# A change to a kernel

A Trainium2 kernel in raw Bass. Each change is traced through the code before it is run; then its result is given, and at the end why.

## The inputs

From the reference program:

~~~python
kernel_name = 'mk_lm_tower_d2_tok_ids512_r4_0f3d0c'
~~~

The reference program's inputs, by name, type and shape:

~~~text
x: int32 [4, 512]
L0_tok_emb_table: float32 [16, 89]
L0_tok_proj_w: float32 [528, 39]
L0_tok_proj_b: float32 [39]
L0_attn_W_q: float32 [8, 128, 64]
L0_attn_W_k: float32 [8, 128, 64]
L0_attn_W_v: float32 [8, 128, 64]
L0_attn_W_o: float32 [8, 64, 128]
L0_ffn_router_w: float32 [128, 4]
L0_ffn_router_b: float32 [4]
L0_ffn_enc_w1: float32 [4, 128, 256]
L0_ffn_enc_b1: float32 [4, 256]
L0_ffn_enc_w2: float32 [4, 256, 256]
L0_ffn_enc_b2: float32 [4, 256]
L0_ffn_enc_g: float32 [4, 256]
L0_ffn_enc_beta: float32 [4, 256]
L0_ffn_attn_in_w: float32 [4, 256, 768]
L0_ffn_attn_in_b: float32 [4, 768]
L0_ffn_attn_out_w: float32 [4, 256, 256]
L0_ffn_attn_out_b: float32 [4, 256]
L0_ffn_lstm_wi_f: float32 [4, 256, 1024]
L0_ffn_lstm_wh_f: float32 [4, 256, 1024]
L0_ffn_lstm_b_f: float32 [4, 1024]
L0_ffn_lstm_wi_b: float32 [4, 256, 1024]
L0_ffn_lstm_wh_b: float32 [4, 256, 1024]
L0_ffn_lstm_b_b: float32 [4, 1024]
L0_ffn_sig_w1: float32 [4, 512, 256]
L0_ffn_sig_b1: float32 [4, 256]
L0_ffn_sig_w2: float32 [4, 256, 256]
L0_ffn_sig_b2: float32 [4, 256]
L0_ffn_tan_w1: float32 [4, 512, 256]
L0_ffn_tan_b1: float32 [4, 256]
L0_ffn_tan_w2: float32 [4, 256, 256]
L0_ffn_tan_b2: float32 [4, 256]
L0_ffn_dec_w1: float32 [4, 256, 256]
L0_ffn_dec_b1: float32 [4, 256]
L0_ffn_dec_w2: float32 [4, 256, 128]
L0_ffn_dec_b2: float32 [4, 128]
L0_ffn_dec_g: float32 [4, 128]
L0_ffn_dec_beta: float32 [4, 128]
L1_attn_A_log: float32 [64]
L1_attn_B_mat: float32 [64, 128]
L1_attn_C_mat: float32 [128, 64]
L1_attn_D_vec: float32 [128]
L1_attn_dt_w: float32 [1, 128]
L1_attn_dt_b: float32 [1]
L1_attn_gamma: float32 [128]
L1_attn_beta: float32 [128]
L1_ffn_W1: float32 [128, 128]
L1_ffn_b1: float32 [128]
L1_ffn_W2: float32 [128, 128]
L1_ffn_b2: float32 [128]
~~~

## The kernel

This version passes the check below. Parts that the changes do not touch are left out, as marked.

~~~python
import concourse.bass as bass
from concourse import mybir
from contextlib import ExitStack
import numpy as np
F32 = mybir.dt.float32
BF16 = mybir.dt.bfloat16
F32R = mybir.dt.float32r
I32 = mybir.dt.int32
ALU = mybir.AluOpType
ACT = mybir.ActivationFunctionType
AX = mybir.AxisListType
P = 128
B, S, D = 4, 512, 128
TOK = B * S
TILES = TOK // P
BT = S // P
EPS = 1e-5
VOCAB, D_EMB = 16, 89
# ... lines 19 to 22 left out
BF = B * N_FRAMES
AH, ADK = 8, 64
E, DM, NH, DH = 4, 256, 16, 16
KH = DM // P
G4 = 4 * DM
NST = 64
def columns(*widths):
    at, out = 0, {}
# ... lines 31 to 35 left out
ATT, ATT_W = columns(("aow", KH * DM), ("wi", 2 * KH * G4))
POST, POST_W = columns(("sw1", 2 * KH * DM), ("tw1", 2 * KH * DM), ("sw2", KH * DM), ("tw2", KH * DM),
                       ("dw1", KH * DM), ("dw2", KH * D))
COLS = {n: KH * i for i, n in enumerate(("eb1", "eg", "ebeta", "qb", "kb", "aob", "sb1", "tb1", "sb2", "tb2", "db1"))}
BLOCKS = G4 // P
COLS["lb"] = KH * len(COLS)
COLS_W = COLS["lb"] + 2 * BLOCKS
# ... lines 43 to 61 left out
class Core:
    def __init__(self, nc, ctx):
        self.nc, self.ctx = nc, ctx
        self.bank = [ctx.enter_context(nc.psum_tensor(f"bank{i}", [P, 512], F32)) for i in range(8)]
        self.h = self.sb(ctx, "h", [P, TILES, D])
        self.xn = self.sb(ctx, "xn", [P, TILES, D])
        self.xT = self.sb(ctx, "xT", [P, TOK])
        self.ident = self.sb(ctx, "ident", [P, P])
        self.route = self.sb(ctx, "route", [P, TILES, E])
    def sb(self, ctx, name, shape, dt=F32):
        return ctx.enter_context(self.nc.sbuf_tensor(name, shape, dt))
    def sems(self, tag, names):
        made = [self.stage.enter_context(self.nc.semaphore(f"{tag}_{n}")) for n in names.split()]
        self.made += made
        return made
# ... lines 77 to 81 left out
def embed(core, d):
    nc = core.nc
    half = BF // 2 * VOCAB
    with ExitStack() as ctx:
# ... lines 86 to 100 left out
        bias = core.sb(ctx, "bias", [1, D])
        up = core.sb(ctx, "up", [BF, TOK])
        ones = core.sb(ctx, "ones", [1, P])
        loaded, zeroed, placed, cast, hot, dft_done, squared, summed, mag_ready, enc_done, enc_ready, h_done, h_kept = \
# ... lines 105 to 215 left out
def causal_attention(core, d):
# ... lines 217 to 223 left out
    with ExitStack() as ctx:
# ... lines 225 to 254 left out
        with nc.Block() as block:
# ... lines 256 to 265 left out
            def _(pe):
# ... lines 267 to 278 left out
                def score(u):
# ... lines 280 to 283 left out
                    lo, hi = qt * P, (qt + 1) * P
# ... lines 285 to 294 left out
                def turn(pair, piece):
# ... lines 296 to 306 left out
                    for head in range(2):
                        for kt in range(BT):
# ... lines 309 to 311 left out
                            for qt in range(kt, BT):
                                lo = at + (qt - kt) * P
# ... lines 314 to 316 left out
                def values(pair):
# ... lines 318 to 320 left out
                    for kt in (0, 1, 3, 2):
# ... lines 322 to 328 left out
                        for head in range(2):
                            piece, at = turned_at(head, kt)
# ... lines 331 to 421 left out
            def _(act):
# ... lines 423 to 426 left out
                def exponent(u):
                    pair, qt = divmod(u, BT)
                    for head in range(2):
# ... lines 430 to 432 left out
                        nc.scalar.activation(p[:, pair % 2, head, qt, 0:width(qt)],
                                             bank[SCORE_BANKS[u % 2][head]][:, 0:width(qt)], ACT.Exp,
                                             bias=negmax[:, pair % 2, qt, head:head + 1],
# ... lines 436 to 510 left out
def experts_encode(core, d):
    nc, bank = core.nc, core.bank
    with ExitStack() as ctx:
        steps = E * B
        w = core.sb(ctx, "ew", [P, 2, ENC_W])
        cols = core.sb(ctx, "ecols", [P, 2, COLS_W])
# ... lines 517 to 549 left out
        with nc.Block() as block:
            @block.sync
            def _(sp):
                def load_expert(e):
                    half = e % 2
# ... lines 555 to 655 left out
            def _(dve):
                def norm(b):
                    if b % B == 0:
                        half = b // B % 2
# ... lines 660 to 662 left out
                    for pair in range(2):
                        dve.wait_ge(h2_mm, 2 * b + pair + 1)
                        nc.vector.tensor_tensor(h2[:, b % 2, 2 * pair:2 * pair + 2],
                                                bank[2 + pair][:].rearrange("p (t n) -> p t n", t=2), rows[:, b // B % 2, 0],
                                                ALU.add).then_inc(h2_kept, 1)
# ... lines 668 to 674 left out
                    nc.vector.tensor_scalar(var[:], mv[:, :, 1], EPS, None, ALU.add).then_inc(var_done, 1)
# ... lines 676 to 678 left out
                    for t in range(BT):
                        nc.vector.tensor_scalar(hn[:, b % 2, t], h2[:, b % 2, t], mv[:, t, 0:1], rstd[:, t:t + 1],
                                                ALU.subtract, ALU.mult).then_inc(normed, 1)
# ... lines 682 to 687 left out
                def last_parts(b):
                    for side in (1, 0):
                        dve.wait_ge(part2[side], b + 1)
                        nc.vector.tensor_tensor(parts[:, b % 2, side, 2], rest[:, side], parts[:, b % 2, side, 1],
                                                ALU.subtract).then_inc(part3[side], 1)
                norm(0)
                for b in range(steps):
                    for c in range(KH):
# ... lines 696 to 698 left out
                        nc.vector.tensor_scalar(qk[:, 1, c], bank[6 + c][:], col(b, "kb", c), None,
                                                ALU.add).then_inc(k_kept, 1)
# ... lines 701 to 708 left out
                    for pair in range(2):
                        dve.wait_ge(v_mm, 2 * b + pair + 1)
                        nc.vector.tensor_tensor(
                            vx[:, b % 2, 2 * pair:2 * pair + 2, :, 0:DH].rearrange("p t h r -> p (t h) r"),
                            bank[4 + pair][:].rearrange("p (t r) -> p t r", r=DH),
                            rows[:, b // B % 2, 1].rearrange("p t (h r) -> p (t h) r", r=DH), ALU.add).then_inc(v_kept, 1)
# ... lines 715 to 719 left out
            def _(act):
# ... lines 721 to 742 left out
                for b in range(steps):
# ... lines 744 to 746 left out
                    for k in range(KH):
                        nc.scalar.activation(hT[:, b % 2, k], bank[4 + k][:], ACT.Identity, scale=col(b, "eg", k),
                                             bias=col(b, "ebeta", k)).then_inc(hT_kept, 1)
# ... lines 750 to 756 left out
                    for c in range(KH):
# ... lines 758 to 760 left out
                        nc.scalar.activation(qk[:, 0, c], bank[6 + c][:], ACT.Identity, scale=float(DH) ** -0.5,
                                             bias=qbs[:, b // B % 2, c:c + 1]).then_inc(q_kept, 1)
# ... lines 763 to 767 left out
ZX_STEPS = 16
SLABS = E * B
PARTS = 3
PIECES, PIECE = 2 * (E // 2) * KH, 2 * G4
SHARE = 512
SHARES = PIECES * PIECE // SHARE
SHARES_IN = 3
def experts_attend(core, d):
    nc, bank = core.nc, core.bank
    core.zs_first = core.sb(core.ctx, "lzsfirst", [P, S // ZX_STEPS, BLOCKS, ZX_STEPS])
# ... lines 778 to 790 stand in the diff
        vx = core.sb(ctx, "bvx", [P, 2, BT, NH, DH + 1])
        pT = core.parts[:, 0:RING_END].bitcast(F32).rearrange("p (r t s) -> p r t s", r=RING, t=BT)
# ... lines 793 to 796 left out
        o = core.zx_first[:, 1].rearrange("p g n t -> p (g n t)").rearrange("p (c s) -> p c s", c=4)
        inv = core.sb(ctx, "binv", [P, BT, NH])
# ... lines 799 to 809 stand in the diff
                  "oturned inverted on onturned oTkept amm akept zmm zkept")
        qk_in = core.sems("ba", "qkin0 qkin1")
        vx_in = core.sems("ba", "vxin0 vxin1")
# ... lines 813 to 818 stand in the diff
        SPLIT_AT, SPLIT_SLABS = 12, -(-SHARES // SHARES_IN)
        PRODUCTS_IN_STEP = (1, 2, 1, 2, 1, 2, 1, 2, 1, 2, 1)
        LAST_STEP = HEADS + 6
        LATE_BANKS = (7, 5, 0, 1)
        def products_of(j):
# ... lines 824 to 827 left out
            first = sum(PRODUCTS_IN_STEP[:at])
            return slab, first, first + PRODUCTS_IN_STEP[at]
        def turned_in(j):
            slab = (j - TURN_AT) // NH - 1
            return (slab, (j - TURN_AT) % NH) if 0 <= slab < SLABS - 1 else (slab, -1)
        def product_bank(slab, n):
            return bank[LATE_BANKS[n % len(LATE_BANKS)] if slab == SLABS - 1 else 7]
        def turn_bank(slab, n):
            return bank[(2, 3, 4, 7)[n] if slab == SLABS - 1 else 7]
        def project_bank(slab, n):
            return bank[(4, 7)[n] if slab == SLABS - 1 else 7]
        with nc.Block() as block:
            @block.sync
            def _(sp):
                def load_heads(slab, half):
                    heads = slice(half * NH // 2, (half + 1) * NH // 2)
                    for side, dst in ((0, qp), (1, kp)):
                        for n, pair in enumerate(PAIRS):
                            src = d["qk"][slab, side, pair[side]].rearrange("(h r) n -> r h n", r=DH)
                            sp.dma_start(dst[n * DH:(n + 1) * DH, heads], src[:, heads]).then_inc(qk_in[half], 16)
                def load_values(slab):
                    sp.dma_start(vx[:, slab % 2].rearrange("p t h r -> p (t h r)"), d["vx"][slab]
                                 ).then_inc(vx_in[slab % 2], 16)
                def load_out_weights(e):
# ... lines 852 to 864 stand in the diff
                    first = group * SHARES_IN
                    n = min(SHARES_IN, SHARES - first)
                    sp.dma_start(wh[:, 0:n].rearrange("p n c -> p (n c)"),
                                 d["wh"][:, first * SHARE:(first + n) * SHARE]).then_inc(wh_in, 16)
                def store_shares(group):
# ... lines 870 to 900 stand in the diff
                        load_heads(slab, 1)
                    if slab == SLABS:
                        sp.wait_ge(scored_t, BT * NH * SLABS)
                        load_parts(RING_END, PIECES * PARTS * PIECE)
# ... lines 905 to 915 stand in the diff
                        load_values(slab + 1)
                        sp.wait_ge(scored_t, BT * NH * slab + BT * NH // 2)
# ... lines 918 to 921 left out
                        load_shares(slab)
                    if 0 < slab < SLABS:
# ... lines 924 to 945 stand in the diff
                    h = j % NH
                    if qt == 0 and h % (NH // 2) == 0:
# ... lines 948 to 980 left out
                def turn_values(slab, qt):
                    if qt == 0:
                        pe.wait_ge(o_kept, 4 * (slab + 1))
                        if slab > 0:
                            pe.wait_ge(z_kept, NH * slab)
# ... lines 986 to 1000 left out
                def project(slab, m):
# ... lines 1002 to 1005 left out
                    elif slab < SLABS - 1:
                        pe.wait_ge(a_kept, KH * slab + m)
                    for k in range(KH):
                        at = ATT["aow"] + k * DM + m * P
                        last = nc.tensor.matmul(project_bank(slab, m)[:], w[:, at:at + P], oT[:, k], start=k == 0,
                                                stop=k == KH - 1)
                    last.then_inc(a_mm, 1)
                def product(slab, n, k):
                    way, block = divmod(n, BLOCKS)
                    if k == 0:
                        held = len(LATE_BANKS) if slab == SLABS - 1 else 1
                        if n == 0:
                            pe.wait_ge(a_kept, KH * (slab + 1))
# ... lines 1019 to 1028 stand in the diff
                for j in range(LAST_STEP):
                    slab, at = turned_in(j)
                    made, first, end = products_of(j)
                    if j < HEADS:
                        score(j, 0)
                        score(j, 1)
                    if 2 <= j < HEADS + 2:
# ... lines 1036 to 1039 left out
                    elif at == 2:
# ... lines 1041 to 1079 left out
            def _(dve):
# ... lines 1081 to 1095 left out
                                            inv[:, qt].unsqueeze(2).broadcast_to([P, NH, DH]), ALU.mult).then_inc(on_done, 1)
                def keep_product(slab, n):
                    way, block = divmod(n, BLOCKS)
# ... lines 1099 to 1109 stand in the diff
                for j in range(LAST_STEP + 1):
                    slab, at = turned_in(j)
                    earlier, first_before, end_before = products_of(j - 1)
                    made, first, end = products_of(j)
                    if end_before > first_before + 1:
                        keep_product(earlier, end_before - 1)
                    if at == 1:
                        divide(slab, 0)
                    elif at == 2:
# ... lines 1119 to 1124 stand in the diff
                    if at == 1:
                        divide(slab, 1)
                    elif at == 2:
# ... lines 1128 to 1136 stand in the diff
            def _(pool):
                def split(j):
                    negated = negmax[:, j % NH]
# ... lines 1140 to 1147 left out
                    nc.gpsimd.tensor_tensor(rest[:], negated, parts[0], ALU.subtract).then_inc(rested, 1)
                    pool.wait_ge(rested, j + 1)
                    nc.gpsimd.tensor_copy(parts[1], rest[:]).then_inc(part2, 1)
                    pool.wait_ge(part2, j + 1)
                    nc.gpsimd.tensor_tensor(parts[2], rest[:], parts[1], ALU.subtract).then_inc(part3, 1)
# ... lines 1153 to 1163 stand in the diff
                        nc.gpsimd.tensor_copy(part_of[0], share).then_inc(wh_step, 1)
                    elif phase == 1:
                        nc.gpsimd.tensor_tensor(share, share, part_of[0], ALU.subtract).then_inc(wh_step, 1)
                    elif phase == 2:
# ... lines 1168 to 1175 stand in the diff
                        split_weights(k)
            @block.scalar
            def _(act):
# ... lines 1179 to 1193 left out
                def keep_divided(slab, k):
                    act.wait_ge(on_turned, KH * slab + k + 1)
                    if k == 0 and slab > 0:
                        act.wait_ge(a_mm, KH * slab)
                    nc.scalar.activation(oT[:, k], turn_bank(slab, k)[:], ACT.Copy).then_inc(oT_kept, 1)
                def keep_projected(slab, m):
                    act.wait_ge(a_mm, KH * slab + m + 1)
                    if m == 0 and slab > 0:
# ... lines 1202 to 1209 stand in the diff
                        keep_values((j - 10) // 4)
                    if at == 4:
                        keep_divided(slab, 1)
                    elif at == 5:
                        keep_projected(slab, 1)
                    if 2 <= j < HEADS + 2:
# ... lines 1216 to 1219 left out
                    elif at == 4:
                        keep_projected(slab, 0)
                    if 2 <= j < HEADS + 2:
# ... lines 1223 to 1228 left out
                for m in range(KH):
                    keep_projected(SLABS - 1, m)
# ... lines 1231 to 1236 left out
HS_STEPS = 32
TURN = 2 * HS_STEPS
def recurrence(core, d):
    nc, bank = core.nc, core.bank
    chains = len(CHAINS)
# ... lines 1242 to 1248 stand in the diff
        z = core.sb(ctx, "lz", [P, chains, 4, UNITS])
        gate = core.sb(ctx, "lgate", [P, chains, 3, UNITS])
        gc = core.sb(ctx, "lgc", [P, chains, 2, UNITS])
# ... lines 1252 to 1257 left out
        def part_of_state(x, m):
            at = x * 2 * KH * 4 * ROWS_OF_8 + m * ROWS_OF_8
            return bass.AP(state[:].tensor, at, [[width, P], [4 * ROWS_OF_8, KH], [KH * 4 * ROWS_OF_8 + B, 2], [1, B]])
        def top_of_state(x, m):
            at = 2 * (x * 2 * KH * 4 * ROWS_OF_8 + m * ROWS_OF_8) + 1
            return bass.AP(whole.tensor, at, [[2 * width, P], [8 * ROWS_OF_8, KH], [2 * (KH * 4 * ROWS_OF_8 + B), 2], [2, B]])
        def units(a):
            return a.rearrange("p (k e b) -> p k e b", k=KH, e=2)
        def four(name):
            return core.sems("ls", " ".join(f"{name}{x}" for x in range(chains)))
        (made, turned, paired, summed, gated, multiplied, celled, tanhed, stated, rest1, ready, placed) = (
            four(n) for n in ("made", "turned", "paired", "summed", "gated", "multiplied", "celled", "tanhed", "stated", "rest1",
# ... lines 1270 to 1276 stand in the diff
        mem = core.xT[:].rearrange("p (k s) -> p k s", k=4)
# ... lines 1278 to 1286 stand in the diff
                         hs[:, way, buf].rearrange("p k g t -> p (k g) t")).then_inc(signal, 16)
        def load_first_states(sp, way):
            lo = (0, HS_STEPS)[way]
            sp.wait_ge(hs_out[way][0], 16 * (S // TURN) + 1)
            sp.dma_start(mem[:, 2 * way:2 * way + 2, lo:lo + S - HS_STEPS],
                         d["hs"][way, :, 0, 0, :, lo:lo + S - HS_STEPS].rearrange("k p t -> p k t")
                         ).then_inc(core.mem_first, 16)
        with nc.Block() as block:
# ... lines 1295 to 1311 left out
            def _(dve):
                def turn_products(x, t):
                    dve.wait_ge(made[x], t + 1)
                    nc.vector.transpose(tz[:, x].rearrange("p (n w) -> p n w", w=SLOT)[:, :, 0:32],
                                        bank[x][:, 0:256].rearrange("p (n c) -> p n c", n=BLOCKS)).then_inc(turned[x], 1)
                def sum_pairs(x, t):
# ... lines 1318 to 1320 left out
                    nc.vector.tensor_tensor(half[:, x], rows[:, 1:3], rows[:, 3:5], ALU.add).then_inc(paired[x], 1)
                def sum_halves(x, t):
                    dve.wait_ge(paired[x], t + 1)
                    nc.vector.tensor_tensor(z[:, x].rearrange("p g u -> p (g u)"),
                                            half[:, x, 0].rearrange("p n r -> p (n r)"),
                                            half[:, x, 1].rearrange("p n r -> p (n r)"), ALU.add).then_inc(summed[x], 1)
# ... lines 1327 to 1329 left out
                def cell(x, t):
                    dve.wait_ge(multiplied[x], t + 2)
                    nc.vector.tensor_tensor(gc[:, x, 1], prod[:, x, 0], prod[:, x, 1], ALU.add).then_inc(celled[x], 1)
# ... lines 1333 to 1375 left out
            def _(pool):
                nc.gpsimd.memset(state[:], 0.0).then_inc(zeroed, 1)
                pool.wait_ge(zeroed, 1)
                for x in range(2):
                    pool.sem_inc(ready[x], 1)
                for tile in (gate, gc, tc, prod):
                    nc.gpsimd.memset(tile[:], 0.0).then_inc(zeroed, 1)
                pool.wait_ge(zeroed, 5)
# ... lines 1384 to 1392 left out
                for way in range(2):
                    for buf in range(2):
                        pool.sem_inc(hs_out[way][buf], 1)
# ... lines 1396 to 1401 left out
                def place_input(x, i):
                    way, g = CHAINS[x]
                    at = i % ZX_STEPS if way == 0 else ZX_STEPS - 1 - i % ZX_STEPS
                    rows = tz[:, x].rearrange("p (n w) -> p n w", n=BLOCKS)[:, :, 32:32 + ROWS_OF_8]
                    nc.gpsimd.tensor_copy(rows, zx[i // ZX_STEPS % 2][:, way, 8 * g:8 * g + 8, :, at].rearrange(
                        "p r n -> p n r")).then_inc(placed[x], 1)
                for t in range(S):
# ... lines 1409 to 1415 stand in the diff
                        keep_state(x, (t - 1) % TURN)
                        place_input(x, t)
# ... lines 1418 to 1427 left out
            def _(sp):
# ... lines 1429 to 1432 left out
                def store_and_load(turn, more):
                    for c in range(TURN // ZX_STEPS):
                        for way in range(2):
                            if more or c < 2:
                                both(way, TURN * turn + ZX_STEPS * (c + 1))
                                load_zx(sp, way, TURN // ZX_STEPS * turn + (c + 2), c % 2)
                            if not more and c == 2:
                                load_first_states(sp, way)
                            if c % 2 == 1:
                                both(way, TURN * turn + ZX_STEPS * (c + 1) + 1)
                                store_hs(sp, way, 2 * turn + c // 2, c // 2,
                                         hs_out[way][c // 2] if more or c == 1 else core.hs_last)
                sp.wait_ge(core.z_last, 2 * 16)
                for way in range(2):
# ... lines 1447 to 1452 stand in the diff
                for way in range(2):
# ... lines 1454 to 1459 stand in the diff
    nc, bank = core.nc, core.bank
    STEPS = E * B
    Y_BANK = 2
    HALVES = B // 2
    IN, OWN, OUT = range(3)
    HIGH, LOW = range(2)
    PRODUCTS = ((HIGH, HIGH), (HIGH, LOW), (LOW, HIGH))
    SPLIT_W = POST["dw2"]
    SPLIT = 512
# ... lines 1469 to 1472 left out
    with ExitStack() as ctx:
# ... lines 1474 to 1476 left out
        cols = core.sb(ctx, "ccols", [P, 2, COLS_W])
# ... lines 1478 to 1526 left out
        (tail_in, masked, wide_ready, a_exp, a_ready, dtu_mm, sig_done, dt_done, da_done, dbu_done, scanned, beta_added,
         y2_mm, normed_beside, centred, h2_done, hb_done, mixed1, acted, mixed2, finished, stored) = core.sems(
            "tl", "in masked wide aexp aready dtumm sig dt da dbu scanned betaadded ymm beside centred h2 hb mix1 acted mix2 "
                  "finished stored")
        n_stats, n_mv, n_var, n_std, n_rstd, n_shift, n_normed, n_turned, n_kept = (
            core.sems("tl", f"{n}0 {n}1 {n}2") for n in ("nstats", "nmv", "nvar", "nstd", "nrstd", "nshift", "normed",
                                                         "turned", "kept"))
        (hid_mm, hid_kept, gate_mm, gate_kept, product, d1_mm, d1_kept, y_mm,
         y_kept, weighted, stats_done, mv_done, var_done, std_done, rstd_done, normed, gained, shifted, summed
         ) = core.sems(
            "ea", "hidmm hidkept gatemm gatekept product d1mm d1kept ymm ykept weighted "
                  "stats mv var std rstd normed gained shifted summed")
        (mem_in, mem_high, mem_low, sw_high, sw_low, tw_high, tw_low, rest_high, rest_low, hid_high, hid_low, g_high,
         g_low) = core.sems("ea", "memin memhigh memlow swhigh swlow twhigh twlow resthigh restlow hidhigh hidlow ghigh "
                                  "glow")
        sw_in, tw_in, rest_in = core.sems("ea", "sw tw rest")
        dw2_in, vectors_in = (core.sems("ea", f"{n}0 {n}1") for n in ("dw2", "vec"))
# ... lines 1544 to 1551 left out
        with nc.Block() as block:
            @block.sync
            def _(sp):
# ... lines 1555 to 1566 left out
                def load_weights(e, lo, hi, signal, split, per_expert):
                    sp.wait_ge(split, per_expert * e)
                    sp.dma_start(w[:, lo:hi], d["w_after"][e, :, lo:hi]).then_inc(signal, 16)
# ... lines 1570 to 1601 left out
            def _(pool):
                def rest_of_states(s):
                    for k in range(4):
                        high, low = (mem_parts[:, s % 2, part, k] for part in (HIGH, LOW))
                        pool.wait_ge(mem_high, 4 * s + k + 1)
                        nc.gpsimd.tensor_tensor(low, memT[:, k], high, ALU.subtract).then_inc(mem_low, 1)
                def split_columns(at, high_done, low_done, n):
                    high, low = (parts[:, part, at:at + SPLIT] for part in (HIGH, LOW))
# ... lines 1610 to 1654 left out
            def _(pe):
# ... lines 1656 to 1744 left out
                def steps_and_inputs(b):
                    half = slice(b % 2 * NST, (b % 2 + 1) * NST)
# ... lines 1747 to 1767 left out
                def read_states(b):
                    half = slice(b % 2 * NST, (b % 2 + 1) * NST)
# ... lines 1770 to 1811 left out
            def _(act):
# ... lines 1813 to 1835 left out
                def normalise(b):
                    act.wait_ge(n_shift[OUT], b + 1 if b < BESIDE else b)
                    for t in range(b * BT, (b + 1) * BT):
                        nc.scalar.activation(core.xn[:, t], h2[:, t], ACT.Identity, scale=norm_rstd[:, OUT, t:t + 1],
                                             bias=shift[:, t:t + 1]).then_inc(n_normed[OUT], 1)
# ... lines 1841 to 1850 left out
                for s in range(STEPS):
                    if s % B == 0:
                        act.wait_ge(vectors_in[s // B % 2], 32 * (s // B // 2 + 1))
                    for m in range(4):
                        bias = col(s, ("sb1", "tb1")[m // 2], m % 2)
# ... lines 1856 to 1866 left out
                    for m in range(4):
                        act.wait_ge(gate_mm, 4 * s + m + 1)
                        nc.scalar.activation(gt[:, m], bank[(m + 2) % 4][:], (ACT.Sigmoid, ACT.Tanh)[m // 2],
                                             bias=col(s, ("sb2", "tb2")[m // 2], m % 2)).then_inc(gate_kept, 1)
# ... lines 1871 to 1909 left out
            def _(dve):
# ... lines 1911 to 2017 left out
                def split_first_weights(e):
# ... lines 2019 to 2023 left out
                    for n in range(2):
                        at = POST["sw1"] + n * SPLIT
                        high, low = (parts[:, part, at:at + SPLIT] for part in (HIGH, LOW))
# ... lines 2027 to 2093 left out
                for t in range(BESIDE * BT, (BESIDE + 1) * BT):
                    nc.vector.tensor_scalar(core.xn[:, t], h2[:, t], norm_mv[:, OUT, t, 0:1], norm_rstd[:, OUT, t:t + 1],
                                            ALU.subtract, ALU.mult).then_inc(normed_beside, 1)
                for b in range(B):
                    finish(b)
def pack(x, **w):
# ... lines 2100 to 2110 left out
    def cols(a):
# ... lines 2112 to 2152 left out
    wh = n.stack([permute_gates(spread(ff["lstm_wh_" + c])) for c in "fb"])
    wh = wh.reshape(2, E // 2, 2, KH, P, BLOCKS, 4, 32)
# ... lines 2155 to 2168 left out
def build(nc, d):
    with ExitStack() as ctx:
        core = Core(nc, ctx)
        d["zx"] = nc.dram_tensor("zx", (2, E, B, P, S * BLOCKS), F32, kind="Internal").ap()
# ... lines 2173 to 2178 stand in the diff
PHASES = [
    embed,
    lambda core, d: layer_norm(core, "ln0"),
# ... lines 2182 to 2201 left out
~~~

## The check

Each version is built for the chip and then run in the instruction-level simulator with its race detector on. The run must end, and the outputs must be finite and agree with the reference within bounds. A version can fail by a data race, a semaphore race, a deadlock, NaN or inf, wrong values, a read of memory that it has not written, or a refusal by the build. The simulator fills memory that was never written with NaN and refuses most reads of bytes that still belong to an earlier tile.

## Change 1, to the kernel above

~~~diff
--- before.py
+++ after.py
@@ -778,13 +778,16 @@
     core.lstm = core.ctx.enter_context(ExitStack())
     core.parts = core.sb(core.lstm, "lparts", [P, PIECES * PARTS * PIECE], BF16)
     core.zx_first = core.sb(core.lstm, "lzxfirst", [P, 2, SLABS, BLOCKS, ZX_STEPS])
-    core.zx_second = core.sb(core.lstm, "lzxsecond", [P, 2, SLABS, BLOCKS, ZX_STEPS])
     core.z_last = core.lstm.enter_context(nc.semaphore("ls_zlast"))
     parts_in, zx_first_in = core.sems("ba", "partsin zxfirst")
     RING_END = RING * BT * S * 2
     with ExitStack() as ctx:
-        w = core.sb(ctx, "bw", [P, ATT_W - KH * G4])
-        wi = (core.zx_first[:, 0].rearrange("p g n t -> p (g n t)"), w[:, ATT["wi"]:])
+        early = core.zx_first[:, 0].rearrange("p g n t -> p (g n t)")
+        w = early[:, 0:ATT["wi"]]
+        wh = early[:, ATT["wi"]:ATT["wi"] + SHARES_IN * SHARE].rearrange("p (i c) -> p i c", i=SHARES_IN)
+        wi = core.h[:].rearrange("p t d -> p (t d)")
+        wi_parts = core.sb(ctx, "bwiparts", [P, 2, 2, KH * G4], F32R)
+        a_parts = core.sb(ctx, "baparts", [P, 2, KH, S], F32R)
         cols = core.sb(ctx, "bcols", [P, COLS_W])
         qp, kp = (core.parts[0:KROWS + 3, RING_END + n * NH * S:RING_END + (n + 1) * NH * S].rearrange(
             "p (h s) -> p h s", h=NH) for n in range(2))
@@ -799,11 +802,14 @@
         on = core.xn[:, 0:BT * NH * DH // D].rearrange("p t d -> p (t d)").rearrange(
             "p (t h r) -> p t h r", t=BT, h=NH)
         oT = core.xT[:, 0:KH * S].rearrange("p (k n) -> p k n", k=KH)
-        aT = core.xT[:, KH * S:2 * KH * S].rearrange("p (k n) -> p k n", k=KH)
-        zs = (core.zs_first, core.zx_second[:].rearrange("p w g n t -> p (w g) n t"))
-        wh = core.sb(ctx, "bwh", [P, SHARES_IN, SHARE])
-        wh_parts = core.sb(ctx, "bwhparts", [P, SHARES_IN, PARTS, SHARE], BF16)
-        wh_in, wh_step, wh_out = core.sems("ba", "whin whstep whout")
+        zs = core.zs_first[:].rearrange("p c n t -> p (c n t)").rearrange(
+            "p (h c n t) -> p h c n t", h=2, n=BLOCKS // 2, t=ZX_STEPS)
+        wh_last = core.sb(ctx, "bwhlast", [P, SHARE], BF16)
+        wh_parts = [half.bitcast(BF16)[:, n * SHARE:(n + 1) * SHARE] for half in (
+            core.xn[:, TILES // 2:TILES].rearrange("p t d -> p (t d)"), core.xT[:, KH * S:2 * KH * S])
+            for n in range(4)] + [wh_last[:]]
+        wh_in, wh_step, wh_out, h_out, a_high = core.sems("ba", "whin whstep whout hout ahigh")
+        wi_high, wi_low = (core.sems("ba", f"{n}0 {n}1") for n in ("wihigh", "wilow"))
         (zeroed, scored, maxed, part1, part2, part3, rested, rows_mm, rows_kept, scored_t, exped, valued,
          o_kept, o_turned, inverted, on_done, on_turned, oT_kept, a_mm, a_kept, z_mm, z_kept) = core.sems(
             "ba", "zeroed scored maxed part1 part2 part3 rested rowsmm rowskept scoredt exped valued okept "
@@ -813,6 +819,10 @@
         z_stored = core.sems("ba", "zstored0 zstored1")
         out_w_in, cols_in = core.sems("ba", "outw cols")
         wi_in = core.sems("ba", "wi0 wi1")
+        HIGH, LOW = range(2)
+        PASSES = ((HIGH, HIGH), (HIGH, LOW), (LOW, HIGH))
+        WI_SHARES = KH * G4 // SHARE
+        SPLIT_WI = (2, 8)
         HEADS = SLABS * NH
         HEADS_IN = 2 * len(PAIRS) * 16
         TURN_AT, PRODUCTS_AT = 6, 11
@@ -852,13 +862,21 @@
                     sp.dma_start(w[:, 0:ATT["wi"]], d["w_attend"][e, :, 0:ATT["wi"]]).then_inc(out_w_in, 16)
                 def load_in_weights(e, way):
                     lo, hi = (ATT["wi"] + (way + n) * KH * G4 for n in range(2))
-                    sp.dma_start(wi[way], d["w_attend"][e, :, lo:hi]).then_inc(wi_in[way], 16)
+                    if way == 1:
+                        sp.wait_ge(wi_low[0], WI_SHARES * (e + 1))
+                    elif e > 0:
+                        sp.wait_ge(wi_low[1], WI_SHARES * e)
+                    else:
+                        sp.wait_ge(h_out, 16)
+                    sp.dma_start(wi, d["w_attend"][e, :, lo:hi]).then_inc(wi_in[way], 16)
                 def load_columns(e):
                     sp.dma_start(cols[:], d["cols"][e]).then_inc(cols_in, 16)
-                def store_products(slab, way):
-                    sp.wait_ge(z_kept, NH * slab + BLOCKS * (way + 1))
-                    sp.dma_start(d["zx"][way, slab // B, slab % B], zs[way][:].rearrange("p c n t -> p (c n t)")
-                                 ).then_inc(core.z_last if slab == SLABS - 1 else z_stored[way], 16)
+                def store_products(slab, quarter):
+                    way, half = divmod(quarter, 2)
+                    sp.wait_ge(z_kept, NH * slab + 4 * (quarter + 1))
+                    sp.dma_start(d["zx"][way, slab // B, slab % B, :, half * S * BLOCKS // 2:(half + 1) * S * BLOCKS // 2],
+                                 zs[:, half].rearrange("p c n t -> p (c n t)")
+                                 ).then_inc(core.z_last if slab == SLABS - 1 and way == 1 else z_stored[half], 16)
                 def share(i):
                     return i // (PIECE // SHARE), i % (PIECE // SHARE)
                 def load_shares(group):
@@ -870,31 +888,34 @@
                     for i in range(group * SHARES_IN, min((group + 1) * SHARES_IN, SHARES)):
                         piece, at = share(i)
                         sp.wait_ge(wh_step, 4 * (i + 1))
-                        sp.dma_start(d["wh_parts"].rearrange("p (i n q c) -> p i n q c", i=PIECES, n=PARTS, c=SHARE)[:, piece, :, at],
-                                     wh_parts[:, i % SHARES_IN]).then_inc(wh_out, 16)
+                        for n in range(PARTS):
+                            sp.dma_start(d["wh_parts"].rearrange("p (i n q c) -> p i n q c", i=PIECES, n=PARTS,
+                                                                 c=SHARE)[:, piece, n, at],
+                                         wh_parts[PARTS * (i % SHARES_IN) + n]).then_inc(wh_out, 16)
                 def load_parts(lo, hi):
                     sp.dma_start(core.parts[:, lo:hi], d["wh_parts"][:, lo:hi]).then_inc(parts_in, 16)
                 def load_first_products(way):
                     chunk = (0, S // ZX_STEPS - 1)[way]
-                    at = chunk * ZX_STEPS * BLOCKS
-                    sp.wait_ge(z_stored[way], 16 * (SLABS - 1))
-                    for e in range(E):
-                        blocks = min(B, SLABS - 1 - e * B)
-                        sp.dma_start(core.zx_first[:, way, e * B:e * B + blocks].rearrange("p g n t -> p g (n t)"),
-                                     d["zx"][way, e, 0:blocks, :, at:at + ZX_STEPS * BLOCKS].rearrange("b p n -> p b n")
-                                     ).then_inc(zx_first_in, 16)
-                def copy_first_products(way):
-                    chunk = (0, S // ZX_STEPS - 1)[way]
-                    sp.wait_ge(z_kept, NH * (SLABS - 1) + BLOCKS * (way + 1))
-                    sp.dma_start(core.zx_first[:, way, SLABS - 1].rearrange("p n t -> p (n t)"),
-                                 zs[way][:, chunk].rearrange("p n t -> p (n t)")).then_inc(zx_first_in, 16)
+                    for half in range(2):
+                        at = half * S * BLOCKS // 2 + chunk * ZX_STEPS * BLOCKS // 2
+                        sp.wait_ge(z_stored[half], 16 * (2 * SLABS - 1 - way))
+                        for e in range(E):
+                            blocks = min(B, SLABS - way - e * B)
+                            sp.dma_start(core.zx_first[:, way, e * B:e * B + blocks, 4 * half:4 * half + 4
+                                                       ].rearrange("p g n t -> p g (n t)"),
+                                         d["zx"][way, e, 0:blocks, :, at:at + ZX_STEPS * BLOCKS // 2
+                                                 ].rearrange("b p n -> p b n")).then_inc(zx_first_in, 16)
+                def copy_first_products(half):
+                    sp.wait_ge(z_kept, NH * (SLABS - 1) + BLOCKS + 4 * (half + 1))
+                    sp.dma_start(core.zx_first[:, 1, SLABS - 1, 4 * half:4 * half + 4].rearrange("p n t -> p (n t)"),
+                                 zs[:, half, S // ZX_STEPS - 1].rearrange("p n t -> p (n t)")).then_inc(zx_first_in, 16)
+                sp.dma_start(d["h_kept"], core.h[:].rearrange("p t d -> p (t d)")).then_inc(h_out, 16)
                 load_heads(0, 0)
                 load_values(0)
                 load_heads(0, 1)
                 load_out_weights(0)
                 load_columns(0)
-                for way in range(2):
-                    load_in_weights(0, way)
+                load_in_weights(0, 0)
                 for slab in range(SLABS + 1):
                     if 0 < slab < SLABS:
                         sp.wait_ge(scored_t, BT * NH * slab)
@@ -905,11 +926,14 @@
                         sp.wait_ge(valued, NH * SLABS - BT)
                         load_parts(0, RING_END // 2)
                     if slab >= 2:
-                        store_products(slab - 2, 1)
                         if (slab - 2) % B == B - 1 and slab < SLABS:
-                            sp.wait_ge(z_mm, NH * (slab - 1))
                             load_in_weights((slab - 1) // B, 1)
+                        for quarter in (2, 3):
+                            store_products(slab - 2, quarter)
+                        if (slab - 2) % B == B - 1 and slab < SLABS:
                             load_columns((slab - 1) // B)
+                    if slab == 1:
+                        load_in_weights(0, 1)
                     if slab < SLABS - 1:
                         if slab > 0:
                             sp.wait_ge(valued, NH * slab)
@@ -924,22 +948,23 @@
                         if slab % B == 0 and slab < SLABS:
                             sp.wait_ge(a_mm, KH * slab)
                             load_out_weights(slab // B)
-                        store_products(slab - 1, 0)
                         if slab % B == 0 and slab < SLABS:
-                            sp.wait_ge(z_mm, NH * (slab - 1) + BLOCKS)
                             load_in_weights(slab // B, 0)
+                        for quarter in range(2):
+                            store_products(slab - 1, quarter)
                 sp.wait_ge(valued, NH * SLABS)
                 load_parts(RING_END // 2, RING_END)
                 sp.wait_ge(o_turned, BT * SLABS)
                 load_first_products(1)
-                sp.wait_ge(z_mm, NH * (SLABS - 1) + BLOCKS)
+                sp.wait_ge(a_mm, KH * SLABS)
+                for quarter in range(2):
+                    store_products(SLABS - 1, quarter)
                 load_first_products(0)
-                for way in range(2):
-                    copy_first_products(way)
-                for way in range(2):
-                    store_products(SLABS - 1, way)
+                for half in range(2):
+                    copy_first_products(half)
+                    store_products(SLABS - 1, 2 + half)
                 sp.wait_ge(parts_in, 3 * 16)
-                sp.wait_ge(zx_first_in, 2 * (E + 1) * 16)
+                sp.wait_ge(zx_first_in, 2 * (2 * E + 1) * 16)
             @block.tensor
             def _(pe):
                 def score(j, qt):
@@ -1019,10 +1044,12 @@
                         elif n >= held:
                             pe.wait_ge(z_kept, NH * slab + n - held + 1)
                         if block == 0 and slab % B == 0:
-                            pe.wait_ge(wi_in[way], 16 * (slab // B + 1))
+                            pe.wait_ge(wi_low[way], WI_SHARES * (slab // B + 1))
                     at = k * G4 + block * P
-                    last = nc.tensor.matmul(product_bank(slab, n)[:], wi[way][:, at:at + P], aT[:, k], start=k == 0,
-                                            stop=k == KH - 1)
+                    for of_w, of_a in PASSES:
+                        last = nc.tensor.matmul(product_bank(slab, n)[:], wi_parts[:, way, of_w, at:at + P],
+                                                a_parts[:, of_a, k], start=k == 0 and (of_w, of_a) == PASSES[0],
+                                                stop=k == KH - 1 and (of_w, of_a) == PASSES[-1])
                     if k == KH - 1:
                         last.then_inc(z_mm, 1)
                 pe.wait_ge(zeroed, 3)
@@ -1099,11 +1126,21 @@
                     dve.wait_ge(z_mm, NH * slab + n + 1)
                     if n == 0 and slab % B == 0:
                         dve.wait_ge(cols_in, 16 * (slab // B + 1))
-                    if block == 0 and slab > 0:
-                        dve.wait_ge(z_stored[way], 16 * slab)
-                    nc.vector.tensor_scalar(zs[way][:, :, block],
+                    quarter, piece = divmod(n, 4)
+                    if piece == 0 and 2 * slab + way > 0:
+                        dve.wait_ge(z_stored[quarter % 2], 16 * (2 * slab + way))
+                    nc.vector.tensor_scalar(zs[:, quarter % 2, :, piece],
                                             product_bank(slab, n)[:].rearrange("p (c t) -> p c t", t=ZX_STEPS),
                                             cols[:, COLS["lb"] + n:COLS["lb"] + n + 1], None, ALU.add).then_inc(z_kept, 1)
+                def rest_of_projected(slab, m):
+                    dve.wait_ge(a_high, KH * slab + m + 1)
+                    dve.wait_ge(a_mm, KH * slab + m + 1)
+                    if m == 0 and slab % B == 0:
+                        dve.wait_ge(cols_in, 16 * (slab // B + 1))
+                    nc.vector.scalar_tensor_tensor(
+                        out=a_parts[:, LOW, m], in0=project_bank(slab, m)[:],
+                        scalar=cols[:, COLS["aob"] + m:COLS["aob"] + m + 1], in1=a_parts[:, HIGH, m], op0=ALU.add,
+                        op1=ALU.subtract).then_inc(a_kept, 1)
                 nc.vector.memset(kp[KROWS:KROWS + 3], 1.0).then_inc(zeroed, 1)
                 nc.vector.tensor_copy(ident16[:], core.ident[:]).then_inc(zeroed, 1)
                 nc.vector.memset(bank[6][:], 0.0).then_inc(zeroed, 1)
@@ -1119,6 +1156,9 @@
                         divide(slab, 2)
                     if j < HEADS:
                         largest(j, 0)
+                    if at == 5:
+                        rest_of_projected(slab, 1)
+                    if j < HEADS:
                         largest(j, 1)
                     if end > first:
                         keep_product(made, first)
@@ -1128,9 +1168,14 @@
                         divide(slab, 3)
                     if j < HEADS:
                         largest(j, 2)
+                    if at == 4:
+                        rest_of_projected(slab, 0)
+                    if j < HEADS:
                         largest(j, 3)
                 for qt in range(BT):
                     divide(SLABS - 1, qt)
+                for m in range(KH):
+                    rest_of_projected(SLABS - 1, m)
                 for n in range(NH):
                     keep_product(SLABS - 1, n)
             @block.gpsimd
@@ -1153,11 +1198,11 @@
                 def split_weights(k):
                     i, phase = divmod(k, 4)
                     share = wh[:, i % SHARES_IN]
-                    part_of = [wh_parts[:, i % SHARES_IN, n] for n in range(PARTS)]
+                    part_of = wh_parts[PARTS * (i % SHARES_IN):PARTS * (i % SHARES_IN + 1)]
                     if k % (4 * SHARES_IN) == 0:
                         pool.wait_ge(wh_in, 16 * (i // SHARES_IN + 1))
                         if i > 0:
-                            pool.wait_ge(wh_out, 16 * i)
+                            pool.wait_ge(wh_out, 16 * PARTS * i)
                     if k > 0:
                         pool.wait_ge(wh_step, k)
                     if phase == 0:
@@ -1168,8 +1213,26 @@
                         nc.gpsimd.tensor_copy(part_of[1], share).then_inc(wh_step, 1)
                     else:
                         nc.gpsimd.tensor_tensor(part_of[2], share, part_of[1], ALU.subtract).then_inc(wh_step, 1)
+                def split_in_weights(e, way, k):
+                    n, phase = divmod(k, 2)
+                    high, low = (wi_parts[:, way, part, n * SHARE:(n + 1) * SHARE] for part in (HIGH, LOW))
+                    raw = wi[:, n * SHARE:(n + 1) * SHARE]
+                    if k == 0:
+                        pool.wait_ge(wi_in[way], 16 * (e + 1))
+                        if e > 0:
+                            pool.wait_ge(z_mm, NH * (B * e - 1) + BLOCKS * (way + 1))
+                    if phase == 0:
+                        nc.gpsimd.tensor_copy(high, raw).then_inc(wi_high[way], 1)
+                    else:
+                        pool.wait_ge(wi_high[way], WI_SHARES * e + n + 1)
+                        nc.gpsimd.tensor_tensor(low, raw, high, ALU.subtract).then_inc(wi_low[way], 1)
                 for j in range(HEADS):
                     split(j)
+                    for e in range(E):
+                        for way in range(2):
+                            k = j - NH * (B * e + 1) - (SPLIT_WI[way] if e > 0 else SPLIT_WI[way] - NH // 2)
+                            if 0 <= k < 2 * WI_SHARES:
+                                split_in_weights(e, way, k)
                     group, k = divmod(j - SPLIT_AT, NH)
                     k += group * 4 * SHARES_IN
                     if group >= 0 and k < min((group + 1) * SHARES_IN, SHARES) * 4:
@@ -1202,8 +1265,8 @@
                         act.wait_ge(z_mm, NH * slab)
                     if m == 0 and slab % B == 0:
                         act.wait_ge(cols_in, 16 * (slab // B + 1))
-                    nc.scalar.activation(aT[:, m], project_bank(slab, m)[:], ACT.Identity,
-                                         bias=cols[:, COLS["aob"] + m:COLS["aob"] + m + 1]).then_inc(a_kept, 1)
+                    nc.scalar.activation(a_parts[:, HIGH, m], project_bank(slab, m)[:], ACT.Identity,
+                                         bias=cols[:, COLS["aob"] + m:COLS["aob"] + m + 1]).then_inc(a_high, 1)
                 for j in range(LAST_STEP):
                     slab, at = turned_in(j)
                     if j >= 10 and j % 4 == 2:
@@ -1242,7 +1305,7 @@
     pairs = E // 2
     with ExitStack() as ctx:
         parts = core.parts[:].rearrange("p (w g k n e q c) -> p w g k n e q c", w=2, g=pairs, k=KH, n=PARTS, e=2, q=QUARTERS)
-        zx = (core.zx_first, core.zx_second)
+        zx = (core.zx_first, core.sb(ctx, "lzxsecond", [P, 2, SLABS, BLOCKS, ZX_STEPS]))
         hs = core.sb(ctx, "lhs", [P, 2, 2, KH, E * B, HS_STEPS])
         tz = core.sb(ctx, "ltz", [P, chains, BLOCKS * SLOT])
         half = core.sb(ctx, "lhalf", [P, chains, 2, BLOCKS, ROWS_OF_8])
@@ -1270,7 +1333,7 @@
                               "ready", "placed"))
         zx_in = [core.sems("ls", "zxin00 zxin01"), core.sems("ls", "zxin10 zxin11")]
         hs_out = [core.sems("ls", "hsout00 hsout01"), core.sems("ls", "hsout10 hsout11")]
-        (zeroed,) = core.sems("ls", "zeroed")
+        zeroed, h_in = core.sems("ls", "zeroed hin")
         core.made.append(core.z_last)
         core.w_first, core.mem_first, core.mem_last, core.hs_last = (
             core.ctx.enter_context(nc.semaphore(f"ls_{n}")) for n in ("wfirst", "memfirst", "memlast", "hslast"))
@@ -1278,9 +1341,11 @@
         LAST_CHUNK = S // HS_STEPS - 1
         def load_zx(sp, way, c, buf):
             first = c * ZX_STEPS if way == 0 else c * -ZX_STEPS + (S - ZX_STEPS)
-            sp.dma_start(zx[buf][:, way].rearrange("p g n t -> p g (n t)"),
-                         d["zx"][way].rearrange("e b p n -> p (e b) n")[:, :, bass.ds(first * BLOCKS, ZX_STEPS * BLOCKS)]
-                         ).then_inc(zx_in[way][buf], 16)
+            for half in range(2):
+                at = first * (BLOCKS // 2) + half * (S * BLOCKS // 2)
+                sp.dma_start(zx[buf][:, way, :, 4 * half:4 * half + 4].rearrange("p g n t -> p g (n t)"),
+                             d["zx"][way].rearrange("e b p n -> p (e b) n")[:, :, bass.ds(at, ZX_STEPS * BLOCKS // 2)]
+                             ).then_inc(zx_in[way][buf], 16)
         def store_hs(sp, way, c, buf, signal):
             first = c * HS_STEPS if way == 0 else c * -HS_STEPS + (S - HS_STEPS)
             sp.dma_start(d["hs"][way].rearrange("k e b p t -> p (k e b) t")[:, :, bass.ds(first, HS_STEPS)],
@@ -1409,7 +1474,7 @@
                     for x, (way, g) in enumerate(CHAINS):
                         if t % ZX_STEPS == 0 and g == 0 and t > 0:
                             chunk = t // ZX_STEPS
-                            pool.wait_ge(zx_in[way][chunk % 2], 16 * ((chunk + 1) // 2))
+                            pool.wait_ge(zx_in[way][chunk % 2], 32 * ((chunk + 1) // 2))
                         if t % HS_STEPS == 1 and g == 0:
                             pool.wait_ge(hs_out[way][t // HS_STEPS % 2], 16 * (t // TURN) + 1)
                         pool.wait_ge(tanhed[x], t + 1)
@@ -1447,6 +1512,7 @@
                     load_zx(sp, way, 1, 1)
                 sp.dma_start(core.zs_first[:].rearrange("p c n t -> p (c n t)")[:, 0:POST["dw2"]],
                              d["w_after"][0, :, 0:POST["dw2"]]).then_inc(core.w_first, 16)
+                sp.dma_start(core.h[:].rearrange("p t d -> p (t d)"), d["h_kept"]).then_inc(h_in, 16)
                 with sp.Fori(0, S // TURN - 1) as turn:
                     store_and_load(turn, True)
                 store_and_load(S // TURN - 1, False)
@@ -1454,6 +1520,7 @@
                     sp.wait_ge(hs_out[way][1], 16 * (S // TURN - 1) + 1)
                 sp.wait_ge(core.mem_first, 2 * 16)
                 sp.wait_ge(core.w_first, 16)
+                sp.wait_ge(h_in, 16)
     core.lstm.close()
 TAIL_LOADS = 12
 def experts_after(core, d):
@@ -2173,6 +2240,7 @@
         d["qk"] = nc.dram_tensor("qk", (E * B + 1, 2, 3, DM, S), BF16, kind="Internal").ap()
         d["vx"] = nc.dram_tensor("vx", (E * B, P, BT * NH * (DH + 1)), F32, kind="Internal").ap()
         d["wh_parts"] = nc.dram_tensor("wh_parts", (P, PIECES * PARTS * PIECE), BF16, kind="Internal").ap()
+        d["h_kept"] = nc.dram_tensor("h_kept", (P, TILES * D), F32, kind="Internal").ap()
         d["hs"] = nc.dram_tensor("hs", (2, KH, E, B, P, S), F32, kind="Internal").ap()
         for phase in PHASES:
             core.run(phase, d)
~~~

### Trace

**Step 1. Hunks in order.**
- Allocation: `core.zx_second`, the old `w`, `wh` and `wh_parts` go. `w` and `wh` become views of `core.zx_first[:, 0]`, and `wi` becomes `core.h` flattened, one buffer for both ways. `wi_parts` and `a_parts` (F32R) are new.
- Views: `zs` is the single `zs_first` split into two halves. `wh_parts` is eight BF16 slices of `xn` and `xT` plus `wh_last`. New semaphores are `h_out`, `a_high`, `wi_high`, `wi_low`.
- Constants: `HIGH`/`LOW`, `PASSES`, `WI_SHARES`, `SPLIT_WI = (2, 8)`.
- SP: `load_in_weights` waits on `wi_low` or `h_out`. Stores go by quarter, shares as three DMAs, and first products per half. `h_kept` is stored. Load order moves.
- PE: `product` waits on `wi_low` and runs three passes per `k`.
- DVE: `keep_product` works by quarter, and `rest_of_projected` is added.
- Pool: `wh_out` wait tripled; `split_in_weights` added to the head loop.
- ACT: `keep_projected` writes `a_parts[:, HIGH]` and signals `a_high`.
- Recurrence: `lzxsecond` is local, `load_zx` is two DMAs (wait 32 per chunk), and `core.h` is reloaded from `h_kept`.
- Build: DRAM `h_kept` added.

**Step 2. Sizes.** `KH = 256 // 128 = 2`, `G4 = 1024`, so one way of input weights is `KH * G4 = 2048` floats. `core.h` has 16 * 128 = 2048, so `wi` fits exactly. `early` has 16 * 8 * 16 = 2048 floats: `w` takes 0:512 and `wh` takes 512:2048. Removed per partition: 16384 + 10240 + 6144 + 9216 = 41984 bytes. Added: 32768 + 8192 + 1024 = 41984 bytes. The attend stage is level. Recurrence still holds the same 16 KiB `zx` buffer, so space is unchanged.

**Step 3. `wh_parts` views.** `on` uses `xn` tiles 0 to 7; the new views use tiles 8 to 15 and columns 1024:2048 of `xT`, where `aT` was. Each half is 1024 floats, or 2048 BF16, so four slices of 512; 4 + 4 + 1 = 9 = `PARTS * SHARES_IN`. Each share now posts 48, and `pool.wait_ge(wh_out, 16 * PARTS * i)` matches.

**Step 4. Quarters of `zs`.** Could way 1 overwrite a half that is still being stored? Before piece 0 of a quarter, DVE waits `z_stored[quarter % 2]` for `16 * (2 * slab + way)`. Slab 0 way 1 waits 16, slab 1 way 0 waits 32, slab 15 way 1 waits 496. Each half receives two stores per slab, except that the last way-1 store signals `z_last`, for 31 in all. `load_first_products(0)` waits 16 * 31 and way 1 waits 16 * 30. Both counts match, and `z_last` still reaches 32.

**Step 5. First-product counts.** Each way issues 2 halves times 4 experts, so 16 DMAs, plus 2 copies: 18. The wait is `2 * (2 * E + 1) * 16` = 18 * 16.

**Step 6. `a_parts`.** ACT reads the bank and signals `a_high`; DVE waits `a_high` before reading the same bank, so the two reads do not collide. PE waits `a_kept`, now incremented by DVE, before reusing bank 7. The write-after-read against the previous slab is covered by ACT's `act.wait_ge(z_mm, NH * slab)`, which DVE inherits through `a_high`. `scalar_tensor_tensor` has one PSUM tensor input and one in SBUF, within the Trainium skill's limit of one PSUM tensor input per Vector instruction.

**Step 7. The shared `wi` buffer, expert 0.** SP at the start runs `load_in_weights(0, 0)`, which waits `h_out` for 16, is met by the `h_kept` store, and then signals `wi_in[0]`. In iteration `slab == 1` it runs `load_in_weights(0, 1)`, which first executes `sp.wait_ge(wi_low[0], WI_SHARES * (e + 1))`. With `WI_SHARES = 2048 // 512 = 4`, that needs `wi_low[0] >= 4`.

Pool computes `k = j - NH * (B * e + 1) - (SPLIT_WI[way] - NH // 2)` for `e == 0`.
- Way 0: `k = j - 16 - (2 - 8) = j - 10`, so k = 0..7 at j = 10..17.
- Way 1: `k = j - 16 - (8 - 8) = j - 16`, so k = 0..7 at j = 16..23.

The question is whether the two ranges overlap. They do, at j = 16 and 17.

**Step 8. Pool at j = 10 to 16.** Way 0: k = 0 writes high 0, k = 1 low 0 (`wi_low[0]` = 1), k = 3 gives 2, k = 5 gives 3. At j = 16 the `way` loop first runs way 0 with k = 6, which is phase 0 and increments only `wi_high[0]`. `wi_low[0]` stays at 3. It then runs way 1 with k = 0, where `if k == 0: pool.wait_ge(wi_in[way], 16 * (e + 1))` demands `wi_in[1] >= 16`.

The first increment of `wi_in[1]` is the DMA in `load_in_weights(0, 1)`, and SP will not issue it until `wi_low[0]` is 4. The fourth increment is way 0 with k = 7, which Pool reaches at j = 17, behind the blocked wait. Pool waits on SP and SP waits on Pool.

**Step 9. Could something else release it?** `wi_low[0]` is incremented only in `split_in_weights` phase 1, on Pool. The two ways use separate semaphores, so way 1 cannot add to it. Pool's waits are in its own program order, so k = 7 cannot pass the wait. Engine timing does not enter. For later experts the offsets 2 and 8 overlap in the same way (way 0 ends at offset 9, way 1 starts at 8), so the same cycle would recur.

**Step 10. Remaining places.** `load_zx` splits at `first * 4` plus a half offset of 2048, which agrees with the stored `(h c n t)` layout; 32 per chunk matches two DMAs. The reload of `core.h` is waited on through `h_in`. The PE placement of `project(slab, 1)` against `rest_of_projected(slab, 0)` lies in lines left out and is not needed for the verdict.

**Step 11. Weighing.** The layouts, counts and space that could be followed all close. The weight split does not: at Pool step j = 16 a wait for `wi_in[1]` stands before the last `wi_low[0]` increment that SP needs in order to load it. This holds on every schedule and comes before any output is made. The forecast is a hang.

Verdict before the run: it deadlocks (chance of passing: 3 in 100).

### Result

The version deadlocked.

~~~text
DeadlockException: Deadlock detected!
simulate(): machine quiescent with 8 timeline(s) still parked — deadlock:
  Core 0: PL waits for SP, SP waits for PL.
  The program has branches, so an instruction said to be still to come may never run.
  Core 0: PL is stuck at I-19364 (TensorCopy, kernel.py:1225): ba_wi1 (Sem234) is 0 and must be >= 16. SP I-5525 (DMACopy, kernel.py:871) would add 16, but SP is stuck at it; 3 more instructions would add to it.
  Core 0: SP is stuck at I-5525 (DMACopy, kernel.py:871): ba_wilow0 (Sem201) is 3 and must be >= 4. PL I-19378 (TensorTensor, kernel.py:1228) would add 1, but comes 8 instructions after I-19364, where PL is stuck; 12 more instructions would add to it.
  Core 0: ACT is stuck at I-22335 (Activation, kernel.py:1244): ba_rowsmm (Sem210) is 17 and must be >= 18. PE I-6714 (Matmult, kernel.py:983) would add 1, but comes 4 instructions after I-6710, where PE is stuck; 238 more instructions would add to it.
  Core 0: PE is stuck at I-6710 (EventSemaphore, just before kernel.py:983): ba_part3 (Sem208) is 17 and must be >= 18. PL I-19376 (TensorTensor, kernel.py:1197) would add 1, but comes 7 instructions after I-19364, where PL is stuck; 238 more instructions would add to it.
  Core 0: DVE is stuck at I-16079 (EventSemaphore, just before kernel.py:1112): ba_scored (Sem204) is 76 and must be >= 77. PE I-6722 (Matmult, kernel.py:976) would add 1, but comes 10 instructions after I-6710, where PE is stuck; 947 more instructions would add to it.
~~~

## Trying a fix

Step 8 found it: Pool's way-1 copy waits for ba_wi1 (0 of 16), while SP's load waits for ba_wilow0 (3 of 4). The split ranges must be disjoint; starting way 0 two heads earlier leaves way 1 finishing before its first product, and cures every expert.

~~~diff
--- before.py
+++ after.py
@@ -823,5 +823,5 @@
         PASSES = ((HIGH, HIGH), (HIGH, LOW), (LOW, HIGH))
         WI_SHARES = KH * G4 // SHARE
-        SPLIT_WI = (2, 8)
+        SPLIT_WI = (0, 8)
         HEADS = SLABS * NH
         HEADS_IN = 2 * len(PAIRS) * 16
~~~

For expert 0, way 0 now runs at j = 8..15 and way 1 at 16..23, so ba_wilow0 reaches 4 before Pool waits for ba_wi1. Later experts use offsets 0..7 and 8..15. The new risk is their earlier z_mm wait: by the printed constants, the eighth product of the previous slab likely falls in that same step and needs only splits already made. Space and counts stay the same; a hidden race in left-out lines remains possible. Chance of passing: 77 in 100.

The patched version passed the check.

The run confirms that separating the ranges removes the cycle, on the simulator and not on a chip. The patch cures the fault and keeps the shared `wi` buffer. It gives up two heads of slack: Pool's way-0 split, with its waits for `wi_in[0]` and `z_mm`, comes two heads earlier. The try's "The split ranges must be disjoint" is too strict: Pool's `way` loop runs way 0 first, so way 1 could share way 0's last step, where k = 7 stands before way 1's wait. The try's "finishing before its first product" rests on left-out lines of `products_of`, a guess not marked there. One constant serves all experts; no other place needs mending.

## Why change 1 failed

The deciding rule comes from the code: an engine's waits hold its own later instructions, so the last release of a buffer must not stand behind a wait for that buffer's next load. Before the change each way had its own weight buffer, and Pool took no part in the reloads, which waited for PE's `z_mm`. A chip would hang too: the Trainium skill's page on debugging hangs names unsatisfiable semaphore waits as a cause.

The trace in hindsight. The forecast was right, by the real cause. Step 8 decided it, on the overlap raised in step 7. Step 9's claim that later experts would block likewise also recounts, though it was not run, since the first cycle stops everything.

Step 5 is wrong as worded: "Each way issues 2 halves times 4 experts, so 16 DMAs". Each way issues 8, and the two ways together 16; the total of 18 with the copies stands.

Step 10 left the order of `project(slab, 1)` and `rest_of_projected(slab, 0)` open, on lines left out. The failing run does not reach that question; the patched version, which keeps those lines, raised no complaint there.

To carry over. When two loads come to share one buffer, and the engine that consumes them interleaves their steps, list its steps in program order and check that the last release of the first load stands before the first wait for the second.
